# A change to a kernel

A Trainium2 kernel in Tile for eight cores. Each change is traced through the code before it is run; then its result is given, and at the end why.

## The inputs

From the reference program:

~~~python
kernel_name = 'mk_seq_preln_d1_jaxref_r4_5cbb7b'
_drawn_inputs = setup_float32
def setup_float32(seed: int=0):
    np.random.seed(seed)
    _w = jnp.asarray
    def _L0_attn_setup():
        import jax, jax.numpy as jnp
        import numpy as np
        B, S, E = (2, 1024, 256)
        H = 16
        W = 64
        def _chunk3(x):
            prev = jnp.pad(x[:, :-1], ((0, 0), (1, 0), (0, 0), (0, 0), (0, 0)))
            nxt = jnp.pad(x[:, 1:], ((0, 0), (0, 1), (0, 0), (0, 0), (0, 0)))
            return jnp.stack([prev, x, nxt], axis=-1)
        key = jax.random.key(0)
        ks = jax.random.split(key, 4)
        hs = jax.random.normal(ks[0], (B, S, E), jnp.float32)
        def lin(k):
            kw, kb = jax.random.split(k)
            return (jax.random.normal(kw, (E, E), jnp.float32) * 0.02, jax.random.normal(kb, (E,), jnp.float32) * 0.02)
        Wq, bq = lin(ks[1])
        Wk, bk = lin(ks[2])
        Wv, bv = lin(ks[3])
        return {'hidden_states': hs, 'Wq': Wq, 'bq': bq, 'Wk': Wk, 'bk': bk, 'Wv': Wv, 'bv': bv}
    _L0_attn_in = _L0_attn_setup()
    def _L0_ffn_setup():
        import jax, jax.numpy as jnp
        import numpy as np
        D = 256
        H = 1024
        E = 8
        TOPK = 2
        CAP_F = 1.25
        key = jax.random.key(0)
        ks = jax.random.split(key, 6)
        sc = 0.02
        return {'x': jax.random.normal(ks[0], (4, 512, D), jnp.float32), 'Wg': jax.random.normal(ks[1], (D, E), jnp.float32) * sc, 'bg': jnp.zeros((E,), jnp.float32), 'W1': jax.random.normal(ks[2], (E, D, H), jnp.float32) * sc, 'W2': jax.random.normal(ks[3], (E, D, H), jnp.float32) * sc, 'W3': jax.random.normal(ks[4], (E, H, D), jnp.float32) * sc}
    _L0_ffn_in = _L0_ffn_setup()
    _d = {'L0_attn_hidden_states': _L0_attn_in['hidden_states'], 'L0_attn_Wq': _L0_attn_in['Wq'], 'L0_attn_bq': _L0_attn_in['bq'], 'L0_attn_Wk': _L0_attn_in['Wk'], 'L0_attn_bk': _L0_attn_in['bk'], 'L0_attn_Wv': _L0_attn_in['Wv'], 'L0_attn_bv': _L0_attn_in['bv'], 'L0_ffn_Wg': _L0_ffn_in['Wg'], 'L0_ffn_bg': _L0_ffn_in['bg'], 'L0_ffn_W1': _L0_ffn_in['W1'], 'L0_ffn_W2': _L0_ffn_in['W2'], 'L0_ffn_W3': _L0_ffn_in['W3']}
    _x0 = _d['L0_attn_hidden_states']
    _d['L0_attn_hidden_states'] = jax.random.normal(jax.random.fold_in(jax.random.key(0), 1), (32, 512, 256), dtype=_x0.dtype)
    del _x0
    return _d
def setup_float32(seed=0):
    import zlib
    import numpy as np
    out = dict(_drawn_inputs(seed))
    spreads = {'L0_ffn_bg': (0.0, 0.749)}
    factors = {'L0_attn_Wq': 8.0,
     'L0_attn_bq': 8.0,
     'L0_attn_Wk': 8.0,
     'L0_attn_bk': 200.0,
     'L0_attn_bv': 2.787,
     'L0_ffn_Wg': 3.457,
     'L0_ffn_W1': 3.033,
     'L0_ffn_W2': 3.0,
     'L0_ffn_W3': 2.999}
    for name, (base, spread) in spreads.items():
        noise = np.random.default_rng([zlib.crc32(name.encode()), seed]).standard_normal(out[name].shape)
        drawn = base * np.exp(spread * noise) if base else spread * noise
        out[name] = jnp.asarray(drawn.astype(out[name].dtype))
    for name, factor in factors.items():
        out[name] = (out[name] * factor).astype(out[name].dtype)
    return out
def setup_inputs():
    return {k: jnp.asarray(v).astype(jnp.bfloat16) for k, v in setup_float32(0).items()}
~~~

## The kernel

This version passes the check below. Parts that the changes do not touch are left out, as marked.

~~~python
from itertools import chain
import concourse.bass as bass
import concourse.tile as tile
from concourse import mybir
from concourse.libnrt import PhysicalAddress, logical_to_physical_core_id
from concourse.masks import make_identity
from concourse.replica_groups import get_dma_mask_from_physical
from concourse.kernels.custom_comms.mesh import (
    tile_mesh_alltoall_device,
)
BF = mybir.dt.bfloat16
F16 = mybir.dt.float16
F32 = mybir.dt.float32
I32 = mybir.dt.int32
U32 = mybir.dt.uint32
ALU = mybir.AluOpType
ACTF = mybir.ActivationFunctionType
AX = mybir.AxisListType
NSTEP = 4
NE = 8
CAP = 2560
EPS = 1e-5
SLOTS = 384
VS = 4096
RW = 304
BIG = 65536.0
DEN_LO = 1e-20
DEN_HI = 1e30
GROUPS = [list(range(8))]
def input_shard_spec():
    return {}
def bc(ap, shape):
    return ap.to_broadcast(shape)
class K:
    def __init__(self, tc, ins, outs):
        self.tc = tc
        self.nc = tc.nc
        self.ins = ins
        self.out = outs[0]
    def consts(self, pool, psum):
        nc, ins = self.nc, self.ins
        self.ident = pool.tile([128, 128], F16, name="ident")
        make_identity(nc, self.ident[:])
        identb = pool.tile([128, 128], BF, name="identb")
        make_identity(nc, identb[:])
        ones = pool.tile([128, 128], F16, name="ones")
        nc.vector.memset(ones[:], 1.0)
        self.ones = ones
        self.c128 = pool.tile([128, 128], F16, name="c128")
        nc.vector.memset(self.c128[:], 1.0 / 128)
        def mask(name, pattern, base, cm, op):
            m = pool.tile([128, 128], F16, name=name)
            nc.gpsimd.affine_select(m[:], ones[:], pattern, op, 0.0, base=base, channel_multiplier=cm)
            return m
        self.tri_incl = mask("tri_incl", [[1, 128]], 0, -1, ALU.is_ge)
        tri_strict = mask("tri_strict", [[1, 128]], 0, -1, ALU.is_gt)
        lt16 = mask("lt16", [[16, 8], [0, 16]], -1, -1, ALU.is_ge)
        le16b = pool.tile([128, 128], F16, name="le16b")
# ... lines 59 to 63 left out
        self.m_eq = pool.tile([128, 128], F16, name="m_eq")
        nc.vector.tensor_copy(self.m_eq[:], tri_strict[:])
        self.m_all0 = pool.tile([128, 128], F16, name="m_all0")
        p0 = pool.tile([128, 1], F32, name="p0")
        self.p0 = p0
        pi = pool.tile([128, 1], I32, name="pi")
        nc.gpsimd.iota(pi[:], [[0, 1]], base=0, channel_multiplier=1)
        pb = pool.tile([128, 1], I32, name="pb")
        nc.vector.tensor_single_scalar(pb[:], pi[:], 15, ALU.bitwise_and)
        nc.vector.tensor_single_scalar(p0[:], pb[:], 0.0, ALU.is_equal)
        nc.vector.tensor_scalar(self.m_all0[:], ones[:], p0[:], None, ALU.mult)
        self.m_pre = pool.tile([128, 128], F16, name="m_pre")
        nc.vector.tensor_scalar(self.m_pre[:], lt16[:], p0[:], None, ALU.mult)
        po = pool.tile([128, 1], I32, name="po")
        nc.vector.tensor_single_scalar(po[:], pi[:], 16, ALU.bitwise_and)
        modd = pool.tile([128, 1], F32, name="modd")
        nc.vector.tensor_single_scalar(modd[:], po[:], 0.0, ALU.not_equal)
        meven = pool.tile([128, 1], F32, name="meven")
        nc.vector.tensor_single_scalar(meven[:], po[:], 0.0, ALU.is_equal)
        self.modd, self.meven = modd, meven
        self.iota8 = pool.tile([128, 8], U32, name="iota8")
        nc.gpsimd.iota(self.iota8[:], [[1, 8]], base=0, channel_multiplier=0)
        nc.vector.tensor_single_scalar(self.base_loc[:], self.iota8[:], float(VS), ALU.mult)
        self.floor1 = pool.tile([128, 8], F32, name="floor1")
        nc.vector.tensor_single_scalar(self.floor1[:], self.base_loc[:], 128.0, ALU.add)
        i128 = pool.tile([128, 128], I32, name="i128")
        nc.gpsimd.iota(i128[:], [[1, 128]], base=0, channel_multiplier=0)
        self.iota128 = pool.tile([128, 128], F16, name="iota128")
        nc.vector.tensor_copy(self.iota128[:], i128[:])
        ih = pool.tile([128, 8, 3], I32, name="ih")
        nc.gpsimd.iota(ih[:], [[VS // 128, 8], [1, 3]], base=0, channel_multiplier=0)
        self.hlist = pool.tile([128, 24], F16, name="hlist")
        nc.vector.tensor_copy(self.hlist[:], ih[:].rearrange("p a b -> p (a b)"))
        ni = pool.tile([128, 16], I32, name="ni")
        nc.gpsimd.iota(ni[:], [[512, 4], [16, 4]], base=0, channel_multiplier=1)
        p48 = pool.tile([128, 1], I32, name="p48")
        nc.vector.tensor_single_scalar(p48[:], pi[:], 4, ALU.arith_shift_right)
        p48f = pool.tile([128, 1], F32, name="p48f")
        nc.vector.tensor_single_scalar(p48f[:], p48[:], 48.0, ALU.mult)
        self.nidx = pool.tile([128, 16], F32, name="nidx")
        nc.vector.tensor_scalar(self.nidx[:], ni[:], p48f[:], None, ALU.add)
        self.trash = pool.tile([128, 1], F32, name="trash")
        nc.vector.tensor_single_scalar(self.trash[:], pi[:], 2048.0, ALU.add)
        self.mhalf = pool.tile([128, 4], F32, name="mhalf")
        nc.gpsimd.memset(self.mhalf[:], -0.5)
        cnt = pool.tile([128, 2], I32, name="cnt")
        nc.gpsimd.iota(cnt[:, 0:1], [[0, 1]], base=0, channel_multiplier=1)
        nc.gpsimd.iota(cnt[:, 1:2], [[0, 1]], base=127, channel_multiplier=-1)
        cf = pool.tile([128, 2], F32, name="cf")
        nc.vector.tensor_copy(cf[:], cnt[:])
        ge1 = pool.tile([128, 2], F32, name="ge1")
        nc.vector.tensor_single_scalar(ge1[:], cf[:], 63.5, ALU.is_lt)
        z1 = pool.tile([128, 2], F32, name="z1")
# ... lines 117 to 121 left out
        for i, nm in enumerate(["Wq", "Wk", "Wv"]):
            w = pool.tile([128, 2, 256], BF, name="wld", bufs=2)
            nc.scalar.dma_start(w[:], ins["L0_attn_" + nm][:, :].rearrange("(t p) d -> p t d", p=128))
            ps = psum.tile([128, 2, 256], BF, name="tp", tag="tp")
            for t in range(2):
                for k in range(2):
                    nc.tensor.transpose(
                        ps[:, k, t * 128:(t + 1) * 128], w[:, t, k * 128:(k + 1) * 128], identb[:]
                    )
            o = pool.tile([128, 2, 256], BF, name="wT" + nm)
            if i == 0:
                nc.vector.tensor_single_scalar(o[:], ps[:], 0.25, ALU.mult)
            else:
                nc.vector.tensor_copy(o[:], ps[:])
            wT.append(o)
        self.WqT, self.WkT, self.WvT = wT
        bq16 = pool.tile([128, 2], BF, name="bq16")
# ... lines 139 to 141 left out
        self.bq = pool.tile([128, 2], F32, name="bq")
        nc.vector.tensor_single_scalar(self.bq[:], bq16[:], 0.25, ALU.mult)
        bk16 = pool.tile([128, 2], BF, name="bk16")
        nc.scalar.dma_start(
            bk16[:], ins["L0_attn_bk"][:].rearrange("(t p) -> p t", p=128), allow_slow_non_contiguous=True
        )
        bk32 = pool.tile([128, 2], F32, name="bk32")
        nc.vector.tensor_single_scalar(bk32[:], bk16[:], -1.0, ALU.mult)
        hm = pool.tile([128, 8], F32, name="hm")
        nc.gpsimd.memset(hm[:], 1.0)
        hm2 = pool.tile([128, 8], F32, name="hm2")
        nc.gpsimd.affine_select(hm2[:], hm[:], [[-16, 8]], ALU.is_ge, 0.0, base=0, channel_multiplier=1)
        hm3 = pool.tile([128, 8], F32, name="hm3")
        nc.gpsimd.affine_select(hm3[:], hm2[:], [[16, 8]], ALU.is_ge, 0.0, base=15, channel_multiplier=-1)
        self.BKn = pool.tile([128, 2, 8], F16, name="BKn")
        for g in range(2):
            nc.vector.tensor_scalar(self.BKn[:, g, :], hm3[:], bk32[:, g:g + 1], None, ALU.mult)
        self.bv = pool.tile([128, 256], BF, name="bv")
        nc.scalar.dma_start(self.bv[:], ins["L0_attn_bv"][:].unsqueeze(0).to_broadcast([128, 256]))
        self.bg = pool.tile([128, 8], BF, name="bg")
        nc.scalar.dma_start(self.bg[:], ins["L0_ffn_bg"][:].unsqueeze(0).to_broadcast([128, 8]))
        self.Wg = pool.tile([128, 2, 8], BF, name="Wg")
        nc.scalar.dma_start(self.Wg[:], ins["L0_ffn_Wg"][:, :].rearrange("(k p) e -> p k e", p=128))
    def load_weights(self, pool, es):
        nc, ins = self.nc, self.ins
        for e in es:
            w1 = pool.tile([128, 2, 1024], BF, name=f"W1_{e}")
            nc.sync.dma_start(w1[:], ins["L0_ffn_W1"][e].rearrange("(k p) h -> p k h", p=128))
            w2 = pool.tile([128, 2, 1024], BF, name=f"W2_{e}")
            nc.sync.dma_start(w2[:], ins["L0_ffn_W2"][e].rearrange("(k p) h -> p k h", p=128))
            w3 = pool.tile([128, 8, 256], BF, name=f"W3_{e}")
            nc.sync.dma_start(w3[:], ins["L0_ffn_W3"][e].rearrange("(k p) d -> p k d", p=128))
            self.W1.append(w1)
            self.W2.append(w2)
            self.W3.append(w3)
    def rstd(self, pool, mv, tag):
        nc = self.nc
        ve = pool.tile([128, 4], F32, name="ve", tag=tag + "ve")
        nc.vector.tensor_single_scalar(ve[:], mv[:, :, 1], EPS, ALU.add)
        r = pool.tile([128, 4], F32, name="rs", tag=tag + "rs")
        nc.gpsimd.tensor_tensor(r[:], ve[:], self.mhalf[:], ALU.pow)
        nb = pool.tile([128, 4], F32, name="nb", tag=tag + "nb")
        nc.gpsimd.tensor_tensor(nb[:], mv[:, :, 0], r[:], ALU.mult)
        nc.gpsimd.tensor_scalar(nb[:], nb[:], -1.0, None, ALU.mult)
        return ve, r, nb
    def load_x(self, j):
        nc = self.nc
        x = self.ins["L0_attn_hidden_states"]
        xt = self.apool.tile([128, 4, 256], BF, name=f"xt{j}", bufs=1)
        nc.sync.dma_start(
            xt[:], x[bass.ds(self.pid + 8 * j, 1), :, :].rearrange("b (t p) d -> p (b t) d", p=128)
        )
        self.xt.append(xt)
    def norm1(self, j):
        nc, pool = self.nc, self.apool
        xt = self.xt[j]
        st = pool.tile([128, 4, 6], F32, name="st")
        mv = pool.tile([128, 4, 2], F32, name="mv")
        for h in range(2):
            for t in (2 * h, 2 * h + 1):
                nc.vector.bn_stats(st[:, t, :], xt[:, t, :])
            for t in (2 * h, 2 * h + 1):
                nc.vector.bn_aggr(mv[:, t, :], st[:, t, :])
            if h == 0:
                yield
                yield
        _, rs, nb = self.rstd(pool, mv, "a")
        xh = pool.tile([128, 4, 256], F16, name=f"xh{j % 3}", bufs=1)
# ... lines 210 to 216 left out
    def front(self, j):
# ... lines 218 to 220 left out
        xT = pool.tile([128, 2, 576], F16, name="xT", bufs=1)
# ... lines 222 to 226 left out
        QT = pool.tile([128, 2, 512], F16, name="QT")
        Kb = pool.tile([128, 2, 8, 2, 64], F16, name="Kb")
# ... lines 229 to 231 left out
        for g in range(2):
            pss = []
            for W in (self.WqT, self.WkT):
                ps = self.pp.tile([128, 512], F32, name="pj", tag="pj")
# ... lines 236 to 241 left out
            Kr = pool.tile([128, 512], F16, name="Kr")
# ... lines 243 to 249 left out
        for w2 in range(2):
            pss = []
            for w in (2 * w2, 2 * w2 + 1):
                sh = w // 2
                ps = self.pp.tile([128, 2, 256], F32, name="pj", tag="pj")
# ... lines 255 to 277 left out
        ps = self.pp.tile([128, 2, 16], F32, name="pj", tag="pj")
# ... lines 279 to 287 left out
    def scores(self, j, g, k):
        nc = self.nc
        xt, QT, Kb, Vb, pad = self.fr[j]
        P = self.P[g]
        lo = 128 if k == 0 else 64
        hi = 384 if k == 3 else 448
        tiles = [self.psS.tile([128, 2, 512], F32, name=f"S{h}", tag=f"S{h}") for h in range(2)]
# ... lines 295 to 311 left out
    def pv(self, j, g, m):
        nc, pool = self.nc, self.apool
        xt, QT, Kb, Vb, pad = self.fr[j]
        P = self.P[g]
        if g == 0 and m == 0:
            self.at.append(pool.tile([128, 4, 256], F32, name="at"))
            self.dn.append(pool.tile([128, 64], F32, name="dn"))
        po = self.po.tile([128, 136], F32, name="po", tag="po")
# ... lines 320 to 330 left out
    def finish_pv(self):
        if self.evac is None:
            return
        nc, pool = self.nc, self.apool
        j, g, m, po = self.evac
        self.evac = None
        at, dn, pad = self.at[j], self.dn[j], self.fr[j][4]
        pov = po[:].rearrange("p (h d) -> p h d", d=17)
        rec = dn[:, (m * 2 + g) * 8:(m * 2 + g + 1) * 8]
        if m in (0, 3):
            den = pool.tile([128, 8], F32, name="den")
            nc.vector.scalar_tensor_tensor(
                den[:], pad[:, m // 3, g * 8:(g + 1) * 8], self.npad[:, m // 3:m // 3 + 1], pov[:, :, 16],
                ALU.mult, ALU.add,
            )
            nc.vector.reciprocal(rec, den[:])
        else:
            nc.vector.reciprocal(rec, pov[:, :, 16])
        nc.vector.tensor_tensor(
            at[:, m, g * 128:(g + 1) * 128].rearrange("p (h d) -> p h d", d=16),
            pov[:, :, 0:16],
            rec.unsqueeze(2).to_broadcast([128, 8, 16]),
            ALU.mult,
        )
    def attention(self):
        E = mybir.EngineType
        with self.tc.manual_schedule(engines={E.PE, E.Activation, E.DVE, E.Pool}):
            self.evac = None
            for j in range(2):
                for _ in self.norm1(j):
                    pass
                if j == 0:
                    for _ in self.front(0):
                        pass
            self.load_weights(self.wts, range(NE - 1))
            norms = chain(self.norm1(2), self.norm1(3))
            fronts, posts, i = [], [], 0
            def run(gens):
                return [p for p in gens if next(p, 0) is None]
            while i < 8 * NSTEP + 4 or posts:
                if i % 8 == 2 and i < 8 * NSTEP - 8:
                    fronts.append(self.front(i // 8 + 1))
                if i % 8 == 1 and 8 < i < 8 * NSTEP + 4:
                    posts.append(self.post(i // 8 - 1))
                self.finish_pv()
                posts, fronts = run(posts), run(fronts)
                if i < 8 * NSTEP:
                    j, r = divmod(i, 8)
                    self.scores(j, r // 4, r % 4)
                if 4 <= i < 8 * NSTEP + 4:
                    j, r = divmod(i - 4, 8)
                    self.pv(j, r // 4, r % 4)
                fronts = run(fronts)
                posts = run(posts)
                next(norms, None)
                i += 1
    def transposes(self, src, pool, tag):
        nc = self.nc
        ps = pool.tile([128, 2, 512], F16, name="tp", tag=tag)
        for t in range(4):
            for k in range(2):
                nc.tensor.transpose(
                    ps[:, k, t * 128:(t + 1) * 128], src[:, t, k * 128:(k + 1) * 128], self.ident[:]
                )
        return ps
    def post(self, j):
        nc, pool = self.nc, self.apool
        last = j == NSTEP - 1
        xt, x1, dn = self.xt[j], self.at[j], self.dn[j]
        st = pool.tile([128, 4, 6], F32, name="st2")
        mv = pool.tile([128, 4, 2], F32, name="mv2")
        lag = 1 if last else 2
        for t in range(4 + lag):
            if t >= lag:
                nc.vector.bn_stats(st[:, t - lag, :], x1[:, t - lag, :])
                nc.vector.bn_aggr(mv[:, t - lag, :], st[:, t - lag, :])
            yield
            if t < 4:
                nc.gpsimd.tensor_tensor(x1[:, t, :], x1[:, t, :], xt[:, t, :], ALU.add)
            if t < 3 + lag:
                yield
        ve, rs, nb = self.rstd(pool, mv, "b")
        snd = pool.tile([128, 4, RW], F16, name="snd")
        for t in range(4):
            if last and t >= 2:
                nc.scalar.activation(
                    snd[:, t, 0:256], x1[:, t, :], ACTF.Identity, bias=nb[:, t:t + 1], scale=rs[:, t:t + 1]
                )
            else:
                (nc.vector if last else nc.gpsimd).tensor_scalar(
                    snd[:, t, 0:256], x1[:, t, :], rs[:, t:t + 1], nb[:, t:t + 1], ALU.mult, ALU.add
                )
        gd = pool.tile([128, 2, 64], F32, name="gd")
        bad = pool.tile([128, 1], F32, name="bad")
# ... lines 425 to 436 left out
        xT = pool.tile([128, 2, 512], F16, name="x2T", bufs=1)
# ... lines 438 to 448 left out
        pg = self.po.tile([128, 4, 8], F32, name="pg", tag="po")
# ... lines 450 to 455 left out
        lg = pool.tile([128, 4, 8], F32, name="lg")
        nc.vector.tensor_tensor(lg[:], pg[:], self.bg[:].unsqueeze(1).to_broadcast([128, 4, 8]), ALU.add)
        mx = pool.tile([128, 4, 8], F32, name="mx")
        mi = pool.tile([128, 4, 8], U32, name="mi")
# ... lines 460 to 463 left out
        dv = pool.tile([128, 4], F32, name="dv")
# ... lines 465 to 472 left out
        th = pool.tile([128, 4], F32, name="th")
# ... lines 474 to 477 left out
        pc = self.po.tile([128, 5, 9], F32, name="pc", tag="po")
# ... lines 479 to 495 left out
        rcv = self.apool.tile([128, 4, RW], F16, name="rcv")
# ... lines 497 to 504 left out
        S = [128, 4, 8]
        pr = self.po.tile([128, 7, 9], F32, name="pr", tag="po")
# ... lines 507 to 519 left out
        slot = pool.tile(S, F32, name="slot")
        gp = pool.tile([128, 8], F32, name="gp")
        seq = pool.tile(S, F32, name="seq")
# ... lines 523 to 525 left out
        )
        nc.vector.tensor_tensor(seq[:], rcv[:, :, 283:291], gp[:].unsqueeze(1).to_broadcast(S), ALU.add)
        nc.vector.tensor_scalar(seq[:], seq[:], CAP + 0.5, BIG, ALU.is_gt, ALU.mult)
        nc.vector.tensor_add(slot[:], slot[:], seq[:])
        prod = pool.tile([128, 2, 4, 8], F32, name="prod")
        nc.vector.tensor_tensor(
            prod[:], rcv[:, :, 265:281].rearrange("p t (c e) -> p c t e", c=2),
            slot[:].unsqueeze(1).to_broadcast([128, 2, 4, 8]), ALU.mult,
        )
        ia = pool.tile([128, 8], F32, name="ia")
        nc.vector.tensor_reduce(ia[:], prod[:].rearrange("p c t e -> p (c t) e"), AX.X, ALU.add)
        ii = pool.tile([128, 8], I32, name="ii")
        nc.vector.tensor_copy(ii[:], ia[:])
        hl = pool.tile([128, 2, 8], I32, name="hl")
# ... lines 540 to 542 left out
        nc.vector.tensor_copy(hf, hl[:])
        nc.vector.tensor_tensor(self.base_loc[:], pr[:, 4, 0:8], self.base_loc[:], ALU.add)
        nc.vector.tensor_tensor(self.base_glb[:], pr[:, 6, :], self.base_glb[:], ALU.add)
        if j == 1:
            nc.vector.tensor_tensor(self.base_loc[:], self.base_loc[:], self.floor1[:], ALU.max)
# ... lines 548 to 550 left out
        pi = self.po.tile([128, 2, 24], F32, name="pi", tag="po")
        self.invert(pool, pi, hf, vals)
        yield
        if j == 0:
            nc.vector.tensor_copy(self.info[:], pi[:])
        else:
            nc.vector.tensor_tensor(self.info[:], pi[:], self.info[:], ALU.add)
        for t in range(4):
            nc.sync.dma_start(self.nview(self.xin, j, t), rcv[:, t, 0:256])
        ms = pool.tile([128, 4, 2], F32, name="ms")
        nc.vector.tensor_add(ms[:], rcv[:, :, 300:302], rcv[:, :, 302:304])
        res = pool.tile([128, 4, 256], BF, name="res", bufs=1)
        for t in range(4):
            nc.gpsimd.tensor_scalar(
                res[:, t, :], rcv[:, t, 0:256], ms[:, t, 1:2], ms[:, t, 0:1], ALU.mult, ALU.add
            )
        for t in range(4):
            nc.sync.dma_start(self.nview(self.yy, j, t), res[:, t, :])
    def invert(self, pool, pi, hf, vals):
        nc = self.nc
        eq = pool.tile([128, 8, 24], F16, name="eq")
        nc.vector.tensor_tensor(
            eq[:], self.hlist[:].unsqueeze(1).to_broadcast([128, 8, 24]),
            hf[:, 0].unsqueeze(2).to_broadcast([128, 8, 24]), ALU.is_equal,
        )
        oh = pool.tile([128, 8, 2, 24], F16, name="oh", bufs=1)
        nc.vector.tensor_tensor(
            oh[:], eq[:].unsqueeze(2).to_broadcast([128, 8, 2, 24]),
            vals.rearrange("p a t c -> p (a t) c").unsqueeze(3).to_broadcast([128, 8, 2, 24]), ALU.mult,
        )
        for i in range(8):
            ol = pool.tile([128, 128], F16, name="ol", bufs=8)
            (nc.vector if i < 4 else nc.gpsimd).tensor_scalar(
                ol[:], self.iota128[:], hf[:, 1, i:i + 1], None, ALU.is_equal
            )
            nc.tensor.matmul(pi[:], ol[:], oh[:, i], start=(i == 0), stop=(i == 7))
    def nview(self, d, j, t):
        return d[j * 512:(j + 1) * 512, :].rearrange("(r t p) f -> t r p f", r=8, t=4)[t]
    def finish_route(self, pool):
        nc = self.nc
        nc.vector.tensor_copy(self.gidx[:], self.info[:, 0, :])
        d = pool.tile([128, 24], F32, name="d")
        z = pool.tile([128, 24], F32, name="z")
        nc.vector.tensor_single_scalar(z[:], self.info[:, 1, :], 0.0, ALU.is_equal)
        nc.vector.tensor_scalar(d[:], self.info[:, 0, :], -1.0, self.trash[:], ALU.mult, ALU.add)
        nc.vector.tensor_mul(d[:], d[:], z[:])
        nc.vector.tensor_add(d[:], d[:], self.info[:, 0, :])
        nc.vector.tensor_copy(self.didx[:], d[:])
    def ffn(self, e):
        nc, pool = self.nc, self.fpool
        NT = SLOTS // 128
        xr = pool.tile([128, NT, 256], F16, name="xr")
        for i in range(NT):
            nc.gpsimd.indirect_dma_start(
                xr[:, i, :],
                None,
                self.xin[:, :],
                bass.IndirectOffsetOnAxis(ap=self.gidx[:, e * NT + i:e * NT + i + 1], axis=0),
            )
        ps = self.ptf.tile([128, 2, SLOTS], F16, name="ftp", tag="ftp")
        for i in range(NT):
            for k in range(2):
                nc.tensor.transpose(
                    ps[:, k, i * 128:(i + 1) * 128], xr[:, i, k * 128:(k + 1) * 128], self.ident[:]
                )
        XT = pool.tile([128, 2, SLOTS], F16, name="XT")
        nc.vector.tensor_copy(XT[:], ps[:])
        h = pool.tile([128, 8, SLOTS], BF, name="h")
        for hh in range(8):
            pa = self.pab.tile([128, SLOTS], F32, name="pa", tag="pa")
            pb = self.pab.tile([128, SLOTS], F32, name="pb", tag="pb")
            for k in range(2):
                nc.tensor.matmul(
                    pa[:], self.W1[e][:, k, hh * 128:(hh + 1) * 128], XT[:, k, :], start=(k == 0), stop=(k == 1)
                )
            for k in range(2):
                nc.tensor.matmul(
                    pb[:], self.W2[e][:, k, hh * 128:(hh + 1) * 128], XT[:, k, :], start=(k == 0), stop=(k == 1)
                )
            sl = pool.tile([128, SLOTS], F32, name="sl", bufs=3)
            nc.scalar.activation(sl[:], pa[:], ACTF.Silu)
            nc.vector.tensor_tensor(h[:, hh, :], sl[:], pb[:], ALU.mult)
        for i in range(NT):
            py = self.pyp.tile([128, 256], F32, name="py", tag="py")
            for hh in range(8):
                nc.tensor.matmul(
                    py[:], h[:, hh, i * 128:(i + 1) * 128], self.W3[e][:, hh, :], start=(hh == 0), stop=(hh == 7)
                )
            y = pool.tile([128, 256], BF, name="y", bufs=4)
            nc.scalar.activation(y[:], py[:], ACTF.Copy, scale=self.info[:, 1, e * NT + i:e * NT + i + 1])
            nc.gpsimd.indirect_dma_start(
                self.yy[:, :],
                bass.IndirectOffsetOnAxis(ap=self.didx[:, e * NT + i:e * NT + i + 1], axis=0),
                y[:],
                None,
                compute_op=ALU.add,
            )
    def run(self):
        nc, tc = self.nc, self.tc
        self.pid = nc.sync.partition_id()
        with tc.sbuf_pool(name="cst", bufs=1) as cst, tc.tile_pool(name="dram", bufs=1, space=bass.MemoryType.DRAM) as dram:
            xin = dram.tile([2048, 256], F16, name="xin")
            yy = dram.tile([2176, 256], BF, name="yy")
            self.xin, self.yy = xin, yy
            self.hf = cst.tile([128, NSTEP, 2, 8], F32, name="hf")
            self.vals = cst.tile([128, NSTEP, 2, 4, 2], F16, name="vals")
            self.info = cst.tile([128, 2, 24], F32, name="info")
            self.gidx = cst.tile([128, 24], I32, name="gidx")
            self.didx = cst.tile([128, 24], I32, name="didx")
            self.base_loc = cst.tile([128, 8], F32, name="base_loc")
            self.base_glb = cst.tile([128, 9], F32, name="base_glb")
            nc.vector.memset(self.base_glb[:], 0.0)
            with tc.psum_pool(name="pt0", bufs=1) as pt0:
                self.consts(cst, pt0)
            zt = cst.tile([128, 256], BF, name="zt")
            nc.gpsimd.memset(zt[:], 0.0)
            nc.gpsimd.dma_start(yy[2048:2176, :], zt[:])
            with tc.sbuf_pool(name="wts", bufs=1) as wts:
                with tc.sbuf_pool(name="att", bufs=2) as apool, tc.sbuf_pool(name="att1", bufs=1) as ap1, \
                        tc.psum_pool(name="psS", bufs=1) as psS, tc.psum_pool(name="pp", bufs=2) as pp, \
                        tc.psum_pool(name="po", bufs=2) as po:
                    self.apool, self.psS, self.pp, self.po = apool, psS, pp, po
                    self.P = [ap1.tile([128, 4, 4, 512], BF, name=f"P{g}") for g in range(2)]
                    self.Vb = [ap1.tile([128, 8, 8, 34], F16, name=f"Vb{g}") for g in range(2)]
                    self.pad = [ap1.tile([128, 2, 16], F32, name=f"pad{g}") for g in range(2)]
                    for g in range(2):
                        nc.gpsimd.memset(self.P[g][:, :, :, 0:64], 0.0)
                        nc.gpsimd.memset(self.P[g][:, :, :, 448:512], 0.0)
                        nc.gpsimd.memset(self.Vb[g][:], 0.0)
                        nc.gpsimd.memset(self.Vb[g][0:64, :, :, 16:17], 1.0)
                        nc.gpsimd.memset(self.Vb[g][64:128, :, :, 33:34], 1.0)
                    self.xt, self.xh, self.fr, self.at, self.dn = [], [], [], [], []
                    for j in range(NSTEP):
                        self.load_x(j)
                    self.wts = wts
                    self.W1, self.W2, self.W3 = [], [], []
                    self.attention()
                self.finish_route(cst)
                with tc.sbuf_pool(name="w7", bufs=1) as w7, tc.sbuf_pool(name="ffn", bufs=2) as fpool, tc.psum_pool(name="pab", bufs=2) as pab, \
                        tc.psum_pool(name="ptf", bufs=1) as ptf, tc.psum_pool(name="pyp", bufs=2) as pyp:
                    self.load_weights(w7, [NE - 1])
                    self.fpool, self.pab, self.ptf, self.pyp = fpool, pab, ptf, pyp
                    for e in range(NE):
                        self.ffn(e)
            with tc.sbuf_pool(name="fin", bufs=1) as fp:
                fa = fp.tile([128, 8, 4096], BF, name="fa")
                self.gather0(fa)
                ov = self.out.rearrange("b (t r p) d -> r (b t) (p d)", r=8, p=16)
                with tc.If(self.pid == 0):
                    for r in range(8):
                        nc.sync.dma_start(ov[r], fa[:, r, :])
    def gather0(self, fa):
        tc = self.tc
        src = self.yy[0:2048, :].rearrange("(p i) f -> p (i f)", p=128)
        with tc.collective(replica_groups=GROUPS, shared_outs=[fa[:]], sems=1) as cc:
            for arm in tc.SwitchCoreId([mybir.EngineType.Pool], n=256):
                me = arm.logical % 8
                phys = [logical_to_physical_core_id(arm.logical - me + r, arm.node_id_4) for r in range(8)]
                masks = [get_dma_mask_from_physical(p, phys[0]) for p in phys]
                to = PhysicalAddress.from_phys(phys[0])
                cc.remote_dma(
                    fa[:, me, :], src, remote_sem=cc.sems[0], pid=to.pnc, routing_id=to.rid,
                    dma_engine_mask=masks[me],
                )
                if me == 0:
                    cc.wait_inc(cc.sems[0], sum(m.bit_count() for m in masks), acquire=[fa[:]])
def kernel(tc, ins, outs):
    K(tc, ins, outs).run()
~~~

## The check

Each version is built for the chip and then run in the instruction-level simulator with its race detector on. The run must end, and the outputs must be finite and agree with the reference within bounds. A version can fail by a data race, a semaphore race, a deadlock, NaN or inf, wrong values, a read of memory that it has not written, or a refusal by the build. The simulator fills memory that was never written with NaN and refuses most reads of bytes that still belong to an earlier tile. Tile gives a tile its slot at its first write; tiles of one tag take their slots in the order in which the code first writes them, while other ready work may be reordered; a deadlock over slots is found when the kernel is built.

## Change 1, to the kernel above

~~~diff
--- before.py
+++ after.py
@@ -1,3 +1,4 @@
+from contextlib import ExitStack
 from itertools import chain
 import concourse.bass as bass
 import concourse.tile as tile
@@ -21,6 +22,8 @@
 CAP = 2560
 EPS = 1e-5
 SLOTS = 384
+PHASES = ((0, 1), (1, 2))
+HALF = 1024
 VS = 4096
 RW = 304
 BIG = 65536.0
@@ -102,8 +105,9 @@
         nc.vector.tensor_single_scalar(p48f[:], p48[:], 48.0, ALU.mult)
         self.nidx = pool.tile([128, 16], F32, name="nidx")
         nc.vector.tensor_scalar(self.nidx[:], ni[:], p48f[:], None, ALU.add)
-        self.trash = pool.tile([128, 1], F32, name="trash")
-        nc.vector.tensor_single_scalar(self.trash[:], pi[:], 2048.0, ALU.add)
+        self.trash = [pool.tile([128, 1], F32, name=f"trash{ph}") for ph in range(2)]
+        for ph in range(2):
+            nc.vector.tensor_single_scalar(self.trash[ph][:], pi[:], float(HALF * (ph + 1)), ALU.add)
         self.mhalf = pool.tile([128, 4], F32, name="mhalf")
         nc.gpsimd.memset(self.mhalf[:], -0.5)
         cnt = pool.tile([128, 2], I32, name="cnt")
@@ -165,11 +169,11 @@
     def load_weights(self, pool, es):
         nc, ins = self.nc, self.ins
         for e in es:
-            w1 = pool.tile([128, 2, 1024], BF, name=f"W1_{e}")
+            w1 = pool.tile([128, 2, 1024], BF, name=f"W1_{e}", bufs=1)
             nc.sync.dma_start(w1[:], ins["L0_ffn_W1"][e].rearrange("(k p) h -> p k h", p=128))
-            w2 = pool.tile([128, 2, 1024], BF, name=f"W2_{e}")
+            w2 = pool.tile([128, 2, 1024], BF, name=f"W2_{e}", bufs=1)
             nc.sync.dma_start(w2[:], ins["L0_ffn_W2"][e].rearrange("(k p) h -> p k h", p=128))
-            w3 = pool.tile([128, 8, 256], BF, name=f"W3_{e}")
+            w3 = pool.tile([128, 8, 256], BF, name=f"W3_{e}", bufs=1)
             nc.sync.dma_start(w3[:], ins["L0_ffn_W3"][e].rearrange("(k p) d -> p k d", p=128))
             self.W1.append(w1)
             self.W2.append(w2)
@@ -367,7 +371,7 @@
             fronts, posts, i = [], [], 0
             def run(gens):
                 return [p for p in gens if next(p, 0) is None]
-            while i < 8 * NSTEP + 4 or posts:
+            while i < 8 * NSTEP + 4:
                 if i % 8 == 2 and i < 8 * NSTEP - 8:
                     fronts.append(self.front(i // 8 + 1))
                 if i % 8 == 1 and 8 < i < 8 * NSTEP + 4:
@@ -384,6 +388,10 @@
                 posts = run(posts)
                 next(norms, None)
                 i += 1
+        self.posts = posts
+    def drain(self):
+        while self.posts:
+            self.posts = [p for p in self.posts if next(p, 0) is None]
     def transposes(self, src, pool, tag):
         nc = self.nc
         ps = pool.tile([128, 2, 512], F16, name="tp", tag=tag)
@@ -555,8 +563,11 @@
             nc.vector.tensor_copy(self.info[:], pi[:])
         else:
             nc.vector.tensor_tensor(self.info[:], pi[:], self.info[:], ALU.add)
-        for t in range(4):
-            nc.sync.dma_start(self.nview(self.xin, j, t), rcv[:, t, 0:256])
+        for ph in range(0 if j < 2 else 1, 2):
+            for t in range(4):
+                nc.sync.dma_start(self.nview(self.xin[ph], j, t), rcv[:, t, 0:256])
+        if j == 1:
+            self.finish_route(0)
         ms = pool.tile([128, 4, 2], F32, name="ms")
         nc.vector.tensor_add(ms[:], rcv[:, :, 300:302], rcv[:, :, 302:304])
         res = pool.tile([128, 4, 256], BF, name="res", bufs=1)
@@ -565,7 +576,7 @@
                 res[:, t, :], rcv[:, t, 0:256], ms[:, t, 1:2], ms[:, t, 0:1], ALU.mult, ALU.add
             )
         for t in range(4):
-            nc.sync.dma_start(self.nview(self.yy, j, t), res[:, t, :])
+            nc.sync.dma_start(self.nview(self.yy[j // 2], j, t), res[:, t, :])
     def invert(self, pool, pi, hf, vals):
         nc = self.nc
         eq = pool.tile([128, 8, 24], F16, name="eq")
@@ -586,61 +597,72 @@
             nc.tensor.matmul(pi[:], ol[:], oh[:, i], start=(i == 0), stop=(i == 7))
     def nview(self, d, j, t):
         return d[j * 512:(j + 1) * 512, :].rearrange("(r t p) f -> t r p f", r=8, t=4)[t]
-    def finish_route(self, pool):
+    def finish_route(self, ph):
         nc = self.nc
-        nc.vector.tensor_copy(self.gidx[:], self.info[:, 0, :])
-        d = pool.tile([128, 24], F32, name="d")
-        z = pool.tile([128, 24], F32, name="z")
-        nc.vector.tensor_single_scalar(z[:], self.info[:, 1, :], 0.0, ALU.is_equal)
-        nc.vector.tensor_scalar(d[:], self.info[:, 0, :], -1.0, self.trash[:], ALU.mult, ALU.add)
+        i0, nt = PHASES[ph]
+        n = NE * nt
+        src = self.info[:].rearrange("p a (e i) -> p a e i", e=NE)[:, :, :, i0:i0 + nt]
+        f = self.cst.tile([128, 2, NE, nt], F32, name=f"inf{ph}")
+        nc.vector.tensor_copy(f[:], src)
+        f2 = f[:].rearrange("p a e i -> p a (e i)")
+        gidx = self.cst.tile([128, n], I32, name=f"gidx{ph}")
+        didx = self.cst.tile([128, n], I32, name=f"didx{ph}")
+        d = self.cst.tile([128, n], F32, name=f"d{ph}")
+        z = self.cst.tile([128, n], F32, name=f"z{ph}")
+        nc.vector.tensor_copy(gidx[:], f2[:, 0])
+        nc.vector.tensor_single_scalar(z[:], f2[:, 1], 0.0, ALU.is_equal)
+        nc.vector.tensor_scalar(d[:], f2[:, 0], -1.0, self.trash[ph][:], ALU.mult, ALU.add)
         nc.vector.tensor_mul(d[:], d[:], z[:])
-        nc.vector.tensor_add(d[:], d[:], self.info[:, 0, :])
-        nc.vector.tensor_copy(self.didx[:], d[:])
-    def ffn(self, e):
+        nc.vector.tensor_add(didx[:], d[:], f2[:, 0])
+        self.idx[ph] = (gidx, didx, f2)
+    def ffn(self, ph, e):
         nc, pool = self.nc, self.fpool
-        NT = SLOTS // 128
-        xr = pool.tile([128, NT, 256], F16, name="xr")
-        for i in range(NT):
+        i0, nt = PHASES[ph]
+        N = nt * 128
+        gidx, didx, inf = self.idx[ph]
+        xr = pool.tile([128, nt, 256], F16, name="xr", tag=f"xr{ph}", bufs=3)
+        for i in range(nt):
             nc.gpsimd.indirect_dma_start(
                 xr[:, i, :],
                 None,
-                self.xin[:, :],
-                bass.IndirectOffsetOnAxis(ap=self.gidx[:, e * NT + i:e * NT + i + 1], axis=0),
+                self.xin[ph][:, :],
+                bass.IndirectOffsetOnAxis(ap=gidx[:, e * nt + i:e * nt + i + 1], axis=0),
             )
-        ps = self.ptf.tile([128, 2, SLOTS], F16, name="ftp", tag="ftp")
-        for i in range(NT):
+        ps = self.ptf.tile([128, 2, N], F16, name="ftp", tag="ftp")
+        for i in range(nt):
             for k in range(2):
                 nc.tensor.transpose(
                     ps[:, k, i * 128:(i + 1) * 128], xr[:, i, k * 128:(k + 1) * 128], self.ident[:]
                 )
-        XT = pool.tile([128, 2, SLOTS], F16, name="XT")
+        XT = pool.tile([128, 2, N], F16, name="XT", tag=f"XT{ph}")
         nc.vector.tensor_copy(XT[:], ps[:])
-        h = pool.tile([128, 8, SLOTS], BF, name="h")
-        for hh in range(8):
-            pa = self.pab.tile([128, SLOTS], F32, name="pa", tag="pa")
-            pb = self.pab.tile([128, SLOTS], F32, name="pb", tag="pb")
-            for k in range(2):
-                nc.tensor.matmul(
-                    pa[:], self.W1[e][:, k, hh * 128:(hh + 1) * 128], XT[:, k, :], start=(k == 0), stop=(k == 1)
-                )
-            for k in range(2):
-                nc.tensor.matmul(
-                    pb[:], self.W2[e][:, k, hh * 128:(hh + 1) * 128], XT[:, k, :], start=(k == 0), stop=(k == 1)
-                )
-            sl = pool.tile([128, SLOTS], F32, name="sl", bufs=3)
+        h = pool.tile([128, 8, N], BF, name="h", tag=f"h{ph}")
+        U = 512 // N
+        for u in range(8 // U):
+            pa = self.pab.tile([128, U, N], F32, name="pa", tag="pa")
+            pb = self.pab.tile([128, U, N], F32, name="pb", tag="pb")
+            for p, W in ((pa, self.W1[e]), (pb, self.W2[e])):
+                for v in range(U):
+                    hh = u * U + v
+                    for k in range(2):
+                        nc.tensor.matmul(
+                            p[:, v, :], W[:, k, hh * 128:(hh + 1) * 128], XT[:, k, :], start=(k == 0), stop=(k == 1)
+                        )
+            sl = pool.tile([128, U, N], F32, name="sl", tag="sl")
             nc.scalar.activation(sl[:], pa[:], ACTF.Silu)
-            nc.vector.tensor_tensor(h[:, hh, :], sl[:], pb[:], ALU.mult)
-        for i in range(NT):
+            nc.vector.tensor_tensor(h[:, u * U:(u + 1) * U, :], sl[:], pb[:], ALU.mult)
+        for i in range(nt):
             py = self.pyp.tile([128, 256], F32, name="py", tag="py")
             for hh in range(8):
                 nc.tensor.matmul(
                     py[:], h[:, hh, i * 128:(i + 1) * 128], self.W3[e][:, hh, :], start=(hh == 0), stop=(hh == 7)
                 )
-            y = pool.tile([128, 256], BF, name="y", bufs=4)
-            nc.scalar.activation(y[:], py[:], ACTF.Copy, scale=self.info[:, 1, e * NT + i:e * NT + i + 1])
+            c = e * nt + i
+            y = pool.tile([128, 256], BF, name="y", tag="y", bufs=4)
+            nc.scalar.activation(y[:], py[:], ACTF.Copy, scale=inf[:, 1, c:c + 1])
             nc.gpsimd.indirect_dma_start(
-                self.yy[:, :],
-                bass.IndirectOffsetOnAxis(ap=self.didx[:, e * NT + i:e * NT + i + 1], axis=0),
+                self.yy[ph][:, :],
+                bass.IndirectOffsetOnAxis(ap=didx[:, c:c + 1], axis=0),
                 y[:],
                 None,
                 compute_op=ALU.add,
@@ -648,15 +670,19 @@
     def run(self):
         nc, tc = self.nc, self.tc
         self.pid = nc.sync.partition_id()
-        with tc.sbuf_pool(name="cst", bufs=1) as cst, tc.tile_pool(name="dram", bufs=1, space=bass.MemoryType.DRAM) as dram:
-            xin = dram.tile([2048, 256], F16, name="xin")
-            yy = dram.tile([2176, 256], BF, name="yy")
-            self.xin, self.yy = xin, yy
+        with ExitStack() as outer:
+            def sb(name, bufs=1, st=outer):
+                return st.enter_context(tc.sbuf_pool(name=name, bufs=bufs))
+            def pm(name, bufs=1, st=outer):
+                return st.enter_context(tc.psum_pool(name=name, bufs=bufs))
+            self.cst = cst = sb("cst")
+            dram = outer.enter_context(tc.tile_pool(name="dram", bufs=1, space=bass.MemoryType.DRAM))
+            self.xin = [dram.tile([HALF * (p + 1), 256], F16, name=f"xin{p}") for p in range(2)]
+            self.yy = [dram.tile([HALF * (p + 1) + 128, 256], BF, name=f"yy{p}") for p in range(2)]
             self.hf = cst.tile([128, NSTEP, 2, 8], F32, name="hf")
             self.vals = cst.tile([128, NSTEP, 2, 4, 2], F16, name="vals")
             self.info = cst.tile([128, 2, 24], F32, name="info")
-            self.gidx = cst.tile([128, 24], I32, name="gidx")
-            self.didx = cst.tile([128, 24], I32, name="didx")
+            self.idx = [None, None]
             self.base_loc = cst.tile([128, 8], F32, name="base_loc")
             self.base_glb = cst.tile([128, 9], F32, name="base_glb")
             nc.vector.memset(self.base_glb[:], 0.0)
@@ -664,12 +690,17 @@
                 self.consts(cst, pt0)
             zt = cst.tile([128, 256], BF, name="zt")
             nc.gpsimd.memset(zt[:], 0.0)
-            nc.gpsimd.dma_start(yy[2048:2176, :], zt[:])
-            with tc.sbuf_pool(name="wts", bufs=1) as wts:
-                with tc.sbuf_pool(name="att", bufs=2) as apool, tc.sbuf_pool(name="att1", bufs=1) as ap1, \
-                        tc.psum_pool(name="psS", bufs=1) as psS, tc.psum_pool(name="pp", bufs=2) as pp, \
-                        tc.psum_pool(name="po", bufs=2) as po:
-                    self.apool, self.psS, self.pp, self.po = apool, psS, pp, po
+            nc.gpsimd.dma_start(self.yy[0][HALF:HALF + 128, :], zt[:])
+            for i in list(range(8)) + [16]:
+                nc.gpsimd.dma_start(self.yy[1][i * 128:(i + 1) * 128, :], zt[:])
+            with ExitStack() as mid:
+                self.wts = sb("wts", 1, mid)
+                self.W1, self.W2, self.W3 = [], [], []
+                self.apool = sb("att", 2, mid)
+                self.po = pm("po", 2, mid)
+                with ExitStack() as inn:
+                    ap1 = sb("att1", 1, inn)
+                    self.psS, self.pp = pm("psS", 1, inn), pm("pp", 2, inn)
                     self.P = [ap1.tile([128, 4, 4, 512], BF, name=f"P{g}") for g in range(2)]
                     self.Vb = [ap1.tile([128, 8, 8, 34], F16, name=f"Vb{g}") for g in range(2)]
                     self.pad = [ap1.tile([128, 2, 16], F32, name=f"pad{g}") for g in range(2)]
@@ -682,16 +713,17 @@
                     self.xt, self.xh, self.fr, self.at, self.dn = [], [], [], [], []
                     for j in range(NSTEP):
                         self.load_x(j)
-                    self.wts = wts
-                    self.W1, self.W2, self.W3 = [], [], []
                     self.attention()
-                self.finish_route(cst)
-                with tc.sbuf_pool(name="w7", bufs=1) as w7, tc.sbuf_pool(name="ffn", bufs=2) as fpool, tc.psum_pool(name="pab", bufs=2) as pab, \
-                        tc.psum_pool(name="ptf", bufs=1) as ptf, tc.psum_pool(name="pyp", bufs=2) as pyp:
-                    self.load_weights(w7, [NE - 1])
-                    self.fpool, self.pab, self.ptf, self.pyp = fpool, pab, ptf, pyp
+                with ExitStack() as inn:
+                    self.fpool = sb("ffn", 2, inn)
+                    self.pab, self.ptf, self.pyp = pm("pab", 2, inn), pm("ptf", 1, inn), pm("pyp", 1, inn)
+                    self.load_weights(self.fpool, [NE - 1])
+                    self.drain()
                     for e in range(NE):
-                        self.ffn(e)
+                        self.ffn(0, e)
+                    self.finish_route(1)
+                    for e in range(NE):
+                        self.ffn(1, e)
             with tc.sbuf_pool(name="fin", bufs=1) as fp:
                 fa = fp.tile([128, 8, 4096], BF, name="fa")
                 self.gather0(fa)
@@ -701,18 +733,27 @@
                         nc.sync.dma_start(ov[r], fa[:, r, :])
     def gather0(self, fa):
         tc = self.tc
-        src = self.yy[0:2048, :].rearrange("(p i) f -> p (i f)", p=128)
+        lo = [y[0:HALF, :].rearrange("(p i) f -> p (i f)", p=64) for y in self.yy]
+        hi = self.yy[1][HALF:2 * HALF, :].rearrange("(p i) f -> p (i f)", p=64)
         with tc.collective(replica_groups=GROUPS, shared_outs=[fa[:]], sems=1) as cc:
             for arm in tc.SwitchCoreId([mybir.EngineType.Pool], n=256):
                 me = arm.logical % 8
                 phys = [logical_to_physical_core_id(arm.logical - me + r, arm.node_id_4) for r in range(8)]
                 masks = [get_dma_mask_from_physical(p, phys[0]) for p in phys]
                 to = PhysicalAddress.from_phys(phys[0])
-                cc.remote_dma(
-                    fa[:, me, :], src, remote_sem=cc.sems[0], pid=to.pnc, routing_id=to.rid,
-                    dma_engine_mask=masks[me],
-                )
+                cc.remote_dma_fused([
+                    bass.RemoteDMATransfer(
+                        dma_engine_mask=masks[me], srcs=lo, alu_op=1,
+                        dsts=[bass.Dst(fa[0:64, me, :], rid=to.rid, pnc=to.pnc, write_sem=cc.sems[0].sem)],
+                    )
+                ])
+                cc.remote_dma_fused([
+                    bass.RemoteDMATransfer(
+                        dma_engine_mask=masks[me], srcs=[hi], alu_op=0,
+                        dsts=[bass.Dst(fa[64:128, me, :], rid=to.rid, pnc=to.pnc, write_sem=cc.sems[0].sem)],
+                    )
+                ])
                 if me == 0:
-                    cc.wait_inc(cc.sems[0], sum(m.bit_count() for m in masks), acquire=[fa[:]])
+                    cc.wait_inc(cc.sems[0], 2 * sum(m.bit_count() for m in masks), acquire=[fa[:]])
 def kernel(tc, ins, outs):
     K(tc, ins, outs).run()
~~~

### Trace

1. The diff, hunk by hunk.
- Import, constants: `ExitStack`, `PHASES = ((0, 1), (1, 2))`, `HALF = 1024`.
- `consts`: `trash` becomes two [128,1] tiles, 1024+p and 2048+p.
- `load_weights`: `bufs=1` per weight tile.
- `attention`: the loop condition loses `or posts`; `self.posts` is stored; `drain` is new.
- `post`: rows go to `xin[0]`/`xin[1]`; `finish_route(0)` runs at j == 1; residual goes to `yy[j // 2]`.
- `finish_route(ph)`: copies of `info` and new index tiles in `cst`.
- `ffn(ph, e)`: 128 or 256 slots, PSUM tiles [128,U,N], new tags.
- `run`: two `xin`, two `yy`, zero DMAs, pool nesting; `att` and `po` outlive `att1`, `psS`, `pp`; then drain, eight `ffn(0, e)`, `finish_route(1)`, eight `ffn(1, e)`.
- `gather0`: two fused remote transfers, one summing two sources; the wait doubles.

2. Trash rows. Phase 0 uses `HALF * 1` = 1024..1151 of a 1152-row `yy0`; phase 1 uses 2048..2175 of 2176. Both in bounds, exact in F32.

3. Weights with `bufs=1` in `fpool`: names differ per expert, so no slot is shared. `W1[7]` is appended by `self.load_weights(self.fpool, [NE - 1])` before any `ffn`. Closed.

4. The loop. Which work did `or posts` carry besides the posts? The body also holds `self.finish_pv()` at its head, and `pv` runs later in the same trip.
- i = 4: `pv(0,0,0)`; its tile is evacuated by `finish_pv` at i = 5. The tuple `j, g, m, po = self.evac` is what the evacuation uses.
- Middle, i = 33: `finish_pv` evacuates the pv of i = 32. There i-4 = 28, so j=3, r=4, g=1, m=0. Then `pv(3,1,1)`.
- i = 35: `finish_pv` evacuates (3,1,2); i-4 = 31 gives `pv(3,1,3)`. Then i becomes 36.

5. What happens at 36? Before, `posts` must be non-empty for another trip. `post(3)` is appended at i = 33 (33 % 8 == 1, 33//8-1 = 3). Each trip runs posts twice: six steps in trips 33, 34, 35. With `last`, lag is 1, and the t loop yields twice for t = 0..3 and once for t = 4, nine yields. So it was alive, trip 36 ran, and its `finish_pv` evacuated (3,1,3).
Now the loop exits at 36. `drain` holds only `next(p, 0)` calls; neither it nor `run` calls `finish_pv`. The last evacuation is therefore dropped, provided `pv` leaves it to the next call.

6. Could `pv` evacuate its own tile? Its lines 320 to 330 are left out. The printed timing speaks for deferral: `post(3)` adds t=0 in its second step at i = 33, right after `finish_pv` of (3,1,0) in that trip; t=1 at 34, t=2 at 35, t=3 at 36. Also `if self.evac is None` and `self.evac = None` serve a one-trip delay. No printed line evacuates elsewhere.

7. Who reads the missing bytes? For (3,1,3), `finish_pv` would write `at[:, 3, 128:256]` and `dn` columns (3*2+1)*8 = 56..63. In `drain`, `post(3)`, stopped after its sixth yield (the one after t=2's add), continues: statistics for t=2 with t=3, yield, then
`nc.gpsimd.tensor_tensor(x1[:, t, :], x1[:, t, :], xt[:, t, :], ALU.add)` with t = 3 and `x1 = self.at[3]`. It reads columns 0..255, of which 128..255 of row 3 were never written under this tile. Step order: step 7 computes `bn_stats` for t=2, and step 8 does this add.
`at` has two slots (pool `att`, bufs=2), so `at[3]` takes the slot of `at[1]`. Those bytes are still the older tile's, and the read is refused. The attention result of the last 128 columns remains in PSUM, unread.

8. Drain and pools. Does `post(3)` find its pools? `self.apool` and `self.po` are in `mid`, still open. The transpose pool at `x2T` is on a left-out line, so its use of a closed `pp` is not judged.

9. Routing at j == 1. `info` holds j = 0 and 1 when `finish_route(0)` copies column 0 of each expert's three into `inf0`. The `floor1` maximum lifts later tokens to slot 128 and beyond, so block 0 is final. Its indices are below 1024, inside `xin0`, whose rows are written for j < 2. An empty slot has index 0 and weight 0 and goes to trash. Phase 1 copies columns 1 and 2 after drain. The copy into `f` shields phase 0 from the later `info` adds.

10. `ffn` PSUM. U is 4 for N=128 and 2 for N=256; pa is 2 KiB, one bank. Does a start in group v damage v-1? The Trainium skill's PSUM page says the first matmul clears bits, not data, across the bank; each group is finished before the next starts, so its sum stays. Banks: po 2, pab 4, ptf 1, pyp 1, eight in all.

11. SBUF in the second `inn`: W7 12288, xr 1536+3072, XT 1024+2048, h 4096+8192, sl 4096, y 2048: 38400 bytes. It replaces `att1`: P 32768, Vb 8704, pad 256, 41728 bytes. The second nest is smaller. `cst` gains only a few hundred bytes.

12. `yy1` rows 0..1023 and 2048..2175 are zeroed; 1024..2047 get residuals of j = 2, 3. `yy0` rows 0..1023 get j = 0, 1, and its trash is zeroed. All accumulate targets have a writer first. The gather views are 64 partitions of 16 rows, 4096 elements, matching `fa[0:64, me, :]` and `fa[64:128, me, :]`. Two transfers per core match the doubled wait; whether `alu_op=1` is an add is not shown.

13. Weighing. The routing split, PSUM grouping and zeroing hold on the printed lines. The removed `or posts` took away the only trip that evacuated `pv(3,1,3)`, and that omission is in the program itself, independent of schedule. The first reader is the Pool add on `at[3]`, row 3. The forecast is a refused read of bytes unwritten by this tile; the reservation is the hidden body of `pv`.

Verdict before the run: it reads memory that it has not written, or goes out of bounds (chance of passing: 6 in 100).

### Result

The version read memory that it had not written, or went out of bounds.

~~~text
concourse.bass_interp.WorkerFailure: Worker process crashed during simulation: 1 (exit code 1), 2 (exit code 1), 3 (exit code 1), 4 (exit code 1), 5 (exit code 1), 6 (exit code 1), 7 (exit code 1), 8 (exit code 1)
Worker 1 raised RuntimeError: Attempt to read data for sbuf tensor at_1824 (id: 206) accessed memory that's potentially conflicting with
- at_923 (line 321, id: 140)
(The other workers' errors are in this exception's `raised`, and on stderr.)
~~~

## Trying a fix

Steps 5 and 7 found this. The message's `at_1824` is likely `self.at[3]`, and `at_923`, made at line 321, likely `self.at[1]` in the same slot. A repair must evacuate (3,1,3) before `drain` runs; one call after the loop does so inside the manual schedule.

~~~diff
--- before.py
+++ after.py
@@ -389,4 +389,5 @@
                 next(norms, None)
                 i += 1
+            self.finish_pv()
         self.posts = posts
     def drain(self):
~~~

The call comes after `pv(3,1,3)` and before the add of t=3, as trip 36 did, so row 3 of `at[3]` is whole before it is read. It takes no new PSUM tile, and `den` is not yet needed by anything later. The remaining risk is what the early stop hid: the drained post outside the manual schedule, the split routing, and above all the fused transfers with `alu_op=1` and their doubled count. Those hold on the printed lines, so a pass is likely. Chance of passing: 83 in 100.

The patched version passed the check.

The pass confirms the deferred evacuation, which rested on left-out lines of `pv`. The patch cures the fault and gives up nothing of the change. "A repair must evacuate (3,1,3) before `drain` runs" is too strict: a call inside `drain`, ahead of the add of t=3, would also come before the first reader. "Those hold on the printed lines" is too strong: steps 8 and 12 left the transpose pool and `alu_op=1` open on those lines. The run accepts both in the simulator; the patched version was not run on a chip. No other printed place needs the call.

## Why change 1 failed

The deciding rule is the simulator's: most reads of bytes that still belong to an earlier tile are refused, the Pool add's among them. Before the change, `or posts` protected the last tile by letting the loop run on past i = 35, and the `finish_pv` of trip 36 came before the add.

A chip would be harmed (not run): by the code, columns 128..255 of row 3 of `at[3]` would hold `at[1]`'s old sum, finite but wrong, and the norm, the routing and the output would use it.

The trace in hindsight. The forecast was right, and by the real cause. Steps 4 and 5 decided it, and step 7 placed the first unwritten read and predicted the slot that the refused read bears out.

Step 6 rested on left-out lines of `pv`; the refused read and the repair settle that the evacuation is deferred. Step 8 left the transpose pool open and step 12 the meaning of `alu_op=1`; the patched version, differing from the failing one only by the added call, passes the check with both.

To carry over. When a loop's exit condition is shortened and its tail moves to another routine, list everything else that the dropped trips did, above all a deferred evacuation one trip behind its producer, and check who now performs the last one before its first reader.
